# A change to a kernel

A Trainium2 kernel in raw Bass. Each change is traced through the code before it is run; then its result is given, and at the end why.

## The inputs

From the reference program:

~~~python
kernel_name = 'mk_decoder_postln_d1_seqx_r8_e9cbe8'
~~~

The reference program's inputs, by name, type and shape:

~~~text
x: float32 [8, 128, 128]
ctx_1024: float32 [8, 128, 128]
L0_attn_qkv_w: float32 [384, 128]
L0_attn_qkv_b: float32 [384]
L0_attn_proj_w: float32 [128, 128]
L0_attn_proj_b: float32 [128]
L0_attn_rel_emb: float32 [16, 199, 8]
L0_xattn_wq: float32 [128, 128]
L0_xattn_wk: float32 [128, 128]
L0_xattn_wv: float32 [128, 128]
L0_xattn_wo: float32 [128, 128]
L0_ffn_router_w: float32 [64, 128]
L0_ffn_correction_bias: float32 [64]
L0_ffn_up_w: float32 [64, 128, 64]
L0_ffn_down_w: float32 [64, 64, 128]
L0_ffn_shared_up_w: float32 [128, 256]
L0_ffn_shared_down_w: float32 [256, 128]
~~~

## The kernel

This version passes the check below. Parts that the changes do not touch are left out, as marked.

~~~python
from contextlib import ExitStack
import concourse.bass as bass
from concourse import mybir
F32 = mybir.dt.float32
BF16 = mybir.dt.bfloat16
F16 = mybir.dt.float16
F32R = mybir.dt.float32r
ALU = mybir.AluOpType
ACT = mybir.ActivationFunctionType
AX = mybir.AxisListType
NB, L, D = 8, 128, 128
H, HD = 16, 8
NG, GH = 4, 4
MAX_REL = 100
NREL = 2 * MAX_REL - 1
REL0 = L - MAX_REL
NEG = 1.0e8
CAUSAL = -1.0e30
SCALE = float(HD) ** -0.5
EPS = 1e-5
TINY = 1e-18
E, TOPK, EG, TOPG = 64, 8, 8, 4
ES = E // EG
IM = 64
NPAIR = E // 2
NSH = 2
ROUTE_SCALE = 2.5
HB = 4
HT = HB * L
NV = HD + 1
NU = NB * NG
STAGES = 2 * NU
LT = 2
LV = LT + 1
MOE0 = STAGES + 1
CH = NPAIR + NSH
ROOTS, ROOT_RING = 2, 5
ROOT_SETS = NPAIR // ROOTS
EARLY = 2 * ROOTS
LD = 4
STEPS = MOE0 + 2 * CH + LD
R = LD + 1
PARTS = 15
GATHERED, BACK, TURN, PROJ, LOG, NORM, TOKENS, USE = 6, 8, 9, 10, 11, 12, 13, 14
BATCHES = [(range(0, 2), 1.35), (range(2, 4), 2.7), (range(4, 6), 1.4), (range(6, 8), 1.4)]
ROUTE0 = [NG * (NB + seqs[-1]) + USE + 1 for seqs, _ in BATCHES]
ROUTE0[2] = NG * (2 * NB - 1) + TURN + 1
ROUTE0[3] = ROUTE0[2] + int((PARTS - 2) / BATCHES[2][1]) + 2
def part_step(q, part):
    return ROUTE0[q] + int(min(part, PARTS - 2) / BATCHES[q][1]) + (part == PARTS - 1)
ROOTS_AT = [part_step(q, PARTS - 1) for q in range(len(BATCHES))]
CT = [ROOTS_AT[1] + 1, ROOTS_AT[3] + 1]
def at_step(s, offset):
    B, rest = divmod(s - offset, NG)
    return B if rest == 0 and 0 <= B < 2 * NB else None
REPS = 4
ROWS = REPS * HD
RING = 3
REST2 = 2 * NB
BS, BX, BP, BO, BM, BN = (1, 4, 0), 2, (3, 7), 5, 6, 7
BH = (0, 1, 3, 4)
PREP_BANKS = [0, 1, 2, 3, 4, 6, 7]
TASKS = (["w_self", "x0", "x1", "q0", "q1", "rel", "k0", "k1", "v0", "v1", "w_cross", "ctx0", "ctx1",
# ... lines 64 to 66 left out
def by_vector(task):
    if task.startswith("bias"):
        i = 4 * int(task[4:])
        return i < REL0 or i >= MAX_REL
    return task in ("w_self", "rel", "v0", "v1")
def out_count(task, vector):
    return sum(by_vector(t) == vector for t in TASKS[:TASKS.index(task) + 1])
def piece(n):
    size = 2 * E * IM // NB
    return n // (NB // 2), slice(n % (NB // 2) * size, (n % (NB // 2) + 1) * size)
def h_bank(k):
    return (0, 1)[k % 2] if k < NSH + EARLY else BH[k % len(BH)]
def early_bank(c):
    return (3, 4)[c % 2]
def loads_of(n):
    return n // ROOT_RING + 1 - (n % ROOT_RING < EARLY // ROOTS)
def units_before(sets):
    f, m = sets // ROOT_SETS, sets % ROOT_SETS
    return f * CH + (NSH + m * ROOTS if m else 0)
def probs_by_vector(U):
    return U % 4 != 3 if U < NU else U % 4 == 0
def shifted_by_vector(U):
    return NU <= U < NU + 4 * NG and U % 2 == 1
def head_of(g, h4):
    return 4 * h4 + g
def probs_copied(U):
    v = probs_by_vector(U)
    return v, sum(probs_by_vector(n) == v for n in range(U + 1))
def decoder_layer(nc, x, ctx_in, qkv_w, qkv_b, proj_w, proj_b, rel_emb, wq, wk, wv, wo,
                  router_w, corr, up_w, down_w, sh_up, sh_down, out):
    with ExitStack() as ctx:
        def sb(name, shape, dt=F32):
            return ctx.enter_context(nc.sbuf_tensor(name, shape, dt))
        def sem(name):
            return ctx.enter_context(nc.semaphore(name))
        ps = [ctx.enter_context(nc.psum_tensor(f"bank{n}", [128, 512], F32)) for n in range(8)]
        with ExitStack() as first:
            def sb1(name, shape, dt=F32):
                return first.enter_context(nc.sbuf_tensor(name, shape, dt))
# ... lines 106 to 114 left out
        x2_hi = sb("x2_hi", [128, NB * L], F32R)
        x2_lo = sb("x2_lo", [128, NB * L], F32R)
        sh_hi = sb("sh_hi", [128, 2, NSH * 128], F32R)
        sh_lo = sb("sh_lo", [128, 2, NSH * 128], F32R)
        with ExitStack() as second:
            def sb2(name, shape, dt=F32):
                return second.enter_context(nc.sbuf_tensor(name, shape, dt))
# ... lines 122 to 134 left out
        unit = sb("unit", [128, 3, HT])
        unit_hi = sb("unit_hi", [128, R, HT], F32R)
        unit_lo = sb("unit_lo", [128, R, HT], F32R)
# ... lines 138 to 154 left out
        corr_row = sb("corr_row", [128, E])
# ... lines 156 to 169 left out
        q_dram, qc_dram = (nc.dram_tensor(f"{n}_dram", (2, D, NB * L), F32, kind="Internal").ap() for n in ("q", "qc"))
        k_dram, kc_dram = (nc.dram_tensor(f"{n}_dram", (REPS, D, NB * L), F32, kind="Internal").ap() for n in ("k", "kc"))
# ... lines 172 to 183 left out
        x2_t = x_t
        r_exp = sb("r_exp", [128, HB, E])
        r_one = sb("r_one", [128, HB, E])
        score = sb("score", [128, HB, E])
        biased = sb("biased", [128, HB, E])
        top_in = sb("top_in", [128, HB, EG, 8])
        gscore = sb("gscore", [128, HB, 16])
# ... lines 191 to 193 left out
        gkeep = sb("gkeep", [128, HB, EG])
        masked = sb("masked", [128, HB, E])
        etop = sb("etop", [128, HB, 8])
        erep = sb("erep", [128, HB, E])
        chosen = sb("chosen", [128, HB, E])
        weight = sb("weight", [128, HB, E])
        wsum = sb("wsum", [128, HB])
        wsum1 = sb("wsum1", [128, HB])
        wrec = sb("wrec", [128, HB])
        comb = sb("comb", [128, HB, E])
        comb_ln, root0, root_inv, root_sum = r_one, biased, erep, masked
        root = sb("root", [128, HB, E])
        root_t = q_lo[0:E, :]
        tiny_col = sb("tiny_col", [128, 1])
        root_dram = nc.dram_tensor("root_dram", (E, NB * L), F32, kind="Internal").ap()
# ... lines 209 to 217 left out
        ld = {n: sem(f"ld_{n}") for n in loads}
# ... lines 219 to 227 left out
        lo_ready = sem("lo_ready")
# ... lines 229 to 255 left out
        down_done = sem("down_done")
# ... lines 257 to 266 left out
        max_ready = sem("max_ready")
        pt_out_v = sem("pt_out_v")
        on_ready = sem("on_ready")
        mom_ready = sem("mom_ready")
        x_norm = sem("x_norm")
        exp_read = sem("exp_read")
        comb_ready = sem("comb_ready")
        root_ready = sem("root_ready")
        root_newton = sem("root_newton")
        hi_ready = sem("hi_ready")
        x2_split = sem("x2_split")
        ymom_ready = sem("ymom_ready")
        y_done = sem("y_done")
# ... lines 280 to 286 left out
        xt_out = sem("xt_out")
        qc_out = sem("qc_out")
        logit_exp = sem("logit_exp")
        ct_out = sem("ct_out")
# ... lines 291 to 295 left out
        def bank_of(task):
            return ps[PREP_BANKS[TASKS.index(task) % len(PREP_BANKS)]]
        def first_root_tiles(q):
            seqs = BATCHES[q][0]
            if q < 2:
                at = slice(seqs[0] % HB, seqs[0] % HB + len(seqs))
                return root0[:, at, :], root_inv[:, at, :]
            at = 2 * len(seqs) * E * (q - 2)
            return tuple(ps[BX][:, at + n * len(seqs) * E:at + (n + 1) * len(seqs) * E]
                         .rearrange("p (n e) -> p n e", e=E) for n in range(2))
        def routing_tiles(q):
            seqs = BATCHES[q][0]
            size = len(seqs)
            at = slice(seqs[0] % HB, seqs[0] % HB + size)
            if q < 2:
                return (r_one[:, at, :], score[:, at, :], weight[:, at, :], erep[:, at, :], root_inv[:, at, :],
                        gtop[:, at, :], grep[:, at, :], gkeep[:, at, :], wsum[:, at])
            bank, small = ps[BN], 3 * size * E
            wide = [bank[:, n * size * E:(n + 1) * size * E].rearrange("p (n e) -> p n e", e=E) for n in range(3)]
            narrow = [bank[:, small + a * size:small + (a + n) * size].rearrange("p (n e) -> p n e", e=n)
                      for a, n in ((0, 8), (8, 16), (24, EG))]
            return (wide[0], wide[1], wide[2], wide[0], wide[0], *narrow, bank[:, small + 32 * size:small + 33 * size])
        @block.sync
        def _(sp):
# ... lines 320 to 339 left out
            def keep(store, parts, what, cols, kept):
                for part in parts:
                    sp.dma_start(store[part, :, cols], what[:, cols]).then_inc(kept, 16)
# ... lines 343 to 356 left out
            def load_piece(n):
                if n >= 2:
                    sp.wait_ge(w_split, n - 1)
                way, cols = piece(n)
                if way == 0:
                    sp.dma_start(incoming[:, n % 2, :].rearrange("p (e i) -> p e i", i=IM),
                                 up_w[cols.start // IM:cols.stop // IM].rearrange("e d i -> d e i"))\
                        .then_inc(ld[f"piece{n % 2}"], 16)
                else:
                    sp.dma_start(incoming[:, n % 2, :].rearrange("p (c d) -> p c d", d=D),
                                 down_w.rearrange("(c e) i d -> (e i) c d", e=2)[:, cols.start // D:cols.stop // D])\
                        .then_inc(ld[f"piece{n % 2}"], 16)
# ... lines 369 to 386 left out
            for B in range(RING, 2 * NB):
# ... lines 388 to 397 left out
                if 0 <= B - 7 < NB:
                    b = B - 7
                    cols = slice(b * L, (b + 1) * L)
                    sp.wait_ge(qc_split, 2 * (b + 1))
                    keep(qc_dram, (0,), q_hi, cols, qc_kept[b % 2])
                    keep(qc_dram, (1,), q_lo, cols, qc_kept[b % 2])
                if 2 <= B - 7 < NB:
                    load_piece(B - 7)
            for f in range(2):
                cols = slice(f * HT, (f + 1) * HT)
                sp.wait_ge(ct_out, f + 1)
                sp.dma_start(root_dram[:, cols], root_t[:, cols]).then_inc(roots_kept, 16)
                if f == 0:
                    sp.wait_ge(w_split, NB)
# ... lines 412 to 429 left out
        def _(pool):
            chain = [0]
            def link(ins):
                chain[0] += 1
                ins.then_inc(pool_chain, 1)
                pool.wait_ge(pool_chain, chain[0])
            link(nc.gpsimd.memset(ident[:, :], 0.0))
            nc.gpsimd.affine_select(out=ident[:, :], in_=ident[:, :], compare_op=ALU.not_equal, fill=1.0,
                                    base=0, pattern=[[-1, 128]], channel_multiplier=1).then_inc(ident_made, 1)
            pool.wait_ge(ident_made, 1)
            nc.gpsimd.tensor_copy(identb[:, :], ident[:, :]).then_inc(pads_made, 1)
            nc.gpsimd.memset(tiny_col[:, :], TINY).then_inc(pads_made, 1)
            nc.gpsimd.memset(rel_t[:, :], 0.0).then_inc(pads_made, 1)
            nc.gpsimd.memset(v_aug[:, :, :, :, HD:NV], 1.0).then_inc(pads_made, 1)
# ... lines 444 to 466 left out
            nc.gpsimd.tensor_tensor(x_tok[:, :, :], x_tok[:, :, :],
                                    pb_row[:, :].unsqueeze(1).broadcast_to([128, NB, D]), ALU.add).then_inc(xb_made, 1)
            pool.wait_ge(task_done, TASKS.index(f"bias{L // 4 - 1}") + 1)
            nc.gpsimd.memset(k_bd2[:, :, :, :].bitcast(F32), 0.0).then_inc(zeroed, 1)
            pool.wait_ge(out_a, sum(not by_vector(t) for t in TASKS))
            pool.wait_ge(k_kept, 16 * REPS)
            nc.gpsimd.tensor_copy(k_hi[:, :].bitcast(F32R), kc_t[:, :]).then_inc(k_split, 1)
            pool.wait_ge(k_split, 2)
            nc.gpsimd.tensor_tensor(kc_t[:, :].bitcast(F32R), kc_t[:, :], k_hi[:, :], ALU.subtract).then_inc(k_split, 1)
            for B in range(2 * NB):
                if 0 <= B - 5 < NB:
                    b = B - 5
                    cols = slice(b * L, (b + 1) * L)
                    pool.wait_ge(qc_out, b + 1)
                    if b == 0:
                        pool.wait_ge(q_kept, 16 * 2)
                    nc.gpsimd.tensor_copy(q_hi[:, cols].bitcast(F32R), q_t[:, cols]).then_inc(qc_split, 1)
                    pool.wait_ge(qc_split, 2 * b + 1)
                    nc.gpsimd.tensor_tensor(q_lo[:, cols].bitcast(F32R), q_t[:, cols], q_hi[:, cols], ALU.subtract)\
                        .then_inc(qc_split, 1)
                if B >= NB:
                    b = B - NB
                    if b == 0:
                        pool.wait_ge(ld["sup"], 16)
                        pool.wait_ge(ld["sdn"], 16)
                        pool.wait_ge(scores_ready, NU)
                        pool.wait_ge(kc_kept, 16 * REPS)
                        nc.gpsimd.tensor_copy(sh_hi[:, :, :], shared[:, :, :]).then_inc(shared_high, 1)
                        pool.wait_ge(shared_high, 1)
                        nc.gpsimd.tensor_tensor(sh_lo[:, :, :], shared[:, :, :], sh_hi[:, :, :], ALU.subtract)
                    way, cols = piece(b)
                    pool.wait_ge(ld[f"piece{b % 2}"], 16 * (b // 2 + 1))
                    nc.gpsimd.tensor_copy(w_hi[:, way, cols], incoming[:, b % 2]).then_inc(w_high, 1)
                    pool.wait_ge(w_high, b + 1)
                    nc.gpsimd.tensor_tensor(w_lo[:, way, cols], incoming[:, b % 2], w_hi[:, way, cols],
                                            ALU.subtract).then_inc(w_split, 1)
            for k in range(-1, 2 * CH):
                if k in (-1, REST2):
                    for b in range(0 if k < 0 else HB, HB if k < 0 else NB):
                        cols = slice(b * L, (b + 1) * L)
                        pool.wait_ge(xt_out, NB + b + 1)
                        nc.gpsimd.tensor_tensor(x2_lo[:, cols], x2_t[:, cols], x2_hi[:, cols],
                                                ALU.subtract).then_inc(x2_split, 1)
                if k >= 0:
                    pool.wait_ge(hi_ready, k + 1)
                    if k >= R:
                        pool.wait_ge(down_done, k - R + 1)
                    nc.gpsimd.tensor_tensor(unit_lo[:, k % R], unit[:, k % 3], unit_hi[:, k % R],
                                            ALU.subtract).then_inc(lo_ready, 1)
        @block.tensor
        def _(pe):
            def start(task):
                n = TASKS.index(task)
                if n >= len(PREP_BANKS):
                    before = TASKS[n - len(PREP_BANKS)]
                    v = by_vector(before)
                    pe.wait_ge(out_v if v else out_a, out_count(before, v))
            def transposes(task, blocks, rows=128):
                start(task)
                for n, src in enumerate(blocks):
                    cols = src.shape[0]
                    last = nc.tensor.transpose(bank_of(task)[:, n * 128:n * 128 + cols], src, ident[0:cols, 0:cols])
                last.then_inc(task_done, 1)
            def project(task, w, src, half):
                start(task)
                nc.tensor.matmul(bank_of(task)[:, :], w, src[:, half * HT:(half + 1) * HT],
                                 start=True, stop=True).then_inc(task_done, 1)
            def values(task, w, src, half):
                start(task)
                for n in range(HB):
                    b = half * HB + n
                    last = nc.tensor.matmul(bank_of(task)[:, n * D:(n + 1) * D], src[:, b * L:(b + 1) * L], w,
                                            start=True, stop=True)
                last.then_inc(task_done, 1)
# ... lines 541 to 590 left out
            def product(bank, w, act, first, last):
                for n, (a, b) in enumerate(((0, 0), (1, 0), (0, 1))):
                    ins = nc.tensor.matmul(bank, w[a], act[b], start=(first and n == 0), stop=(last and n == 2),
                                           skip_group_check=True)
                return ins
# ... lines 596 to 615 left out
            def wait_probs(U):
                v, n = probs_copied(U)
                pe.wait_ge(pt_out_v if v else pt_out_a, n)
            def transpose_probs(U):
                pe.wait_ge(exp_done, U + 1)
                if U >= 2:
                    wait_probs(U - 2)
                for h4 in range(GH):
                    last = nc.tensor.transpose(ps[BP[U % 2]][:, h4 * L:(h4 + 1) * L],
                                               probs[:, U % 3, h4 * L:(h4 + 1) * L], ident[:, :])
                last.then_inc(probst_ready, 1)
            def values_of(U):
                B, g = U // NG, U % NG
                wait_probs(U)
                if g == 0 and B >= 1:
                    pe.wait_ge(ot_out, B)
                for h4 in range(GH):
                    last = nc.tensor.matmul(ps[BO][32 * h4:32 * h4 + NV, g * L:(g + 1) * L],
                                            v_aug[:, B // NB, B % NB, head_of(g, h4), :],
                                            probs_t[:, U % 3, h4 * L:(h4 + 1) * L], start=True, stop=True)
                last.then_inc(pv_done, 1)
            def read_tokens(B):
                pe.wait_ge(qc_out, B + 1) if B < NB else pe.wait_ge(logit_exp, B - NB + 1)
            def back(B):
                pe.wait_ge(ot_out, B + 1)
                if B >= 1:
                    pe.wait_ge(on_ready, B)
                if B >= 2:
                    read_tokens(B - 2)
                for g in range(NG):
                    last = nc.tensor.transpose(ps[BM][:, g * 128:(g + 1) * 128], o_t[:, B % 2, g * 128:(g + 1) * 128],
                                               ident[:, :])
                last.then_inc(back_ready, 1)
            def turn_outputs(B):
                pe.wait_ge(on_ready, B + 1)
                if B >= 1:
                    pe.wait_ge(mom_ready, B)
                nc.tensor.transpose(ps[BX][:, 0:128], o_norm[:, B % 2, :], ident[:, :]).then_inc(ont_ready, 1)
            def output_projection(B):
                pe.wait_ge(ont_out, B + 1)
                w = w_t[:, 3, :] if B < NB else wc_t[:, 3, :]
                nc.tensor.matmul(ps[BX][:, 0:D], on_t[:, B % 2, :], w, start=True, stop=True)\
                    .then_inc(proj_ready, 1)
            def turn_tokens(B):
                pe.wait_ge(x_norm, B + 1)
                src = (x1_tok if B < NB else x2_tok)[:, B % NB, :]
                pe.wait_ge(on_ready, min(B + 2, 2 * NB))
                nc.tensor.transpose(ps[BM][:, 0:D], src, ident[:, :]).then_inc(xt_ready, 1)
            def use_tokens(B):
                b = B % NB
                pe.wait_ge(xt_out, B + 1)
                if B < NB:
                    nc.tensor.matmul(ps[BM][:, 0:L], wc_t[:, 0, :], x1_t[:, b % 2, :], start=True, stop=True)\
                        .then_inc(q_ready, 1)
                else:
                    nc.tensor.matmul(ps[BM][:, 0:E], x2_t[:, b * L:(b + 1) * L], rw_t[:, :],
                                     start=True, stop=True).then_inc(logit_ready, 1)
            def turn_weights(f):
                pe.wait_ge(root_ready, 2 * (f + 1))
                if f == 0:
                    pe.wait_ge(exp_done, STAGES - 2)
                for n in range(HB):
                    last = nc.tensor.transpose(ps[(4, BN)[f]][0:E, n * L:(n + 1) * L], root[:, n, :], ident[:, :])
                last.then_inc(ct_ready, 1)
            def expert_up(k):
# ... lines 681 to 685 left out
                else:
                    pe.wait_ge(scaled_ready, k - len(BH) + 1)
                if c == -NSH:
                    pe.wait_ge(x2_split, (f + 1) * HB)
                if k == 0:
                    pe.wait_ge(w_split, 1)
# ... lines 692 to 699 left out
            def spread_root(c):
                if c == 0:
                    wait_probs(STAGES - 1)
                    pe.wait_ge(ct_out, 1)
                    pe.wait_ge(consts_made, 5)
                if c >= 2:
                    pe.wait_ge(root_copied, c - 1)
                nc.tensor.matmul(ps[early_bank(c)][:, :],
                                 pick[:, c, :], root_t[:, 0:HT], start=True, stop=True).then_inc(root_spread, 1)
            def expert_down(k):
                f, c = k // CH, k % CH - NSH
# ... lines 711 to 721 left out
            def turn_y(f):
                pe.wait_ge(y_out_t, f + 1)
                if f == 0:
                    pe.wait_ge(on_ready, 2 * NB)
                    read_tokens(2 * NB - 1)
                else:
                    pe.wait_ge(ymom_ready, 1)
                for n in range(HB):
                    last = nc.tensor.transpose(ps[BM][:, n * D:(n + 1) * D], y_t[:, n * L:(n + 1) * L], ident[:, :])
                last.then_inc(yback_ready, 1)
# ... lines 732 to 762 left out
        def _(act):
            chain = [0]
            def link(ins):
                chain[0] += 1
                ins.then_inc(a_chain, 1)
                act.wait_ge(a_chain, chain[0])
            act.preload_act_table_set("natural_log_exp_and_others")
            def done(task):
                act.wait_ge(task_done, TASKS.index(task) + 1)
                return bank_of(task)[:, :]
# ... lines 773 to 808 left out
            def exps(U):
                act.wait_ge(max_ready, U + 1)
                if shifted_by_vector(U):
                    nc.scalar.activation(probs[:, U % 3, :], probs[:, U % 3, :], ACT.Exp).then_inc(exp_done, 1)
                    return
                if U >= 3:
                    act.wait_ge(probst_ready, U - 2)
                for h4 in range(GH):
                    last = nc.scalar.activation(probs[:, U % 3, h4 * L:(h4 + 1) * L],
                                                ps[BS[U % 3]][:, h4 * L:(h4 + 1) * L], ACT.Exp,
                                                bias=neg_max[:, U % 4, h4:h4 + 1])
                last.then_inc(exp_done, 1)
            def probs_out(U):
                act.wait_ge(probst_ready, U + 1)
                if U >= 3:
                    act.wait_ge(pv_done, U - 2)
                nc.scalar.copy(probs_t[:, U % 3, :], ps[BP[U % 2]][:, :]).then_inc(pt_out_a, 1)
            def outputs_out(B):
                act.wait_ge(pv_done, NG * (B + 1))
                if B >= 2:
                    act.wait_ge(back_ready, B - 1)
                nc.scalar.copy(o_t[:, B % 2, :], ps[BO][:, :]).then_inc(ot_out, 1)
            def turned_out(B):
                act.wait_ge(ont_ready, B + 1)
                if B >= 2:
                    act.wait_ge(proj_ready, B - 1)
                nc.scalar.copy(on_t[:, B % 2, :], ps[BX][:, 0:128]).then_inc(ont_out, 1)
            def log_variance(B):
                act.wait_ge(mom_ready, B + 1)
                chain[0] += 1
                nc.scalar.activation(ln_var[:, B % 2], moments[:, B % 2, 1:2], ACT.Ln, bias=eps_col[:, :])\
                    .then_inc(a_chain, 1)
            def deviation(B):
                act.wait_ge(a_chain, chain[0])
                nc.scalar.activation(rstd[:, B % 2], ln_var[:, B % 2], ACT.Exp, scale=-0.5).then_inc(rstd_ready, 1)
            def tokens_out(B):
                act.wait_ge(xt_ready, B + 1)
                b = B % NB
                if 2 <= B < NB:
                    act.wait_ge(q_ready, B - 1)
                if B == NB:
                    act.wait_ge(task_done, len(TASKS))
                dst = x1_t[:, b % 2, :] if B < NB else x2_t[:, b * L:(b + 1) * L]
                if B >= NB:
                    nc.scalar.copy(x2_hi[:, b * L:(b + 1) * L], ps[BM][:, 0:D])
                nc.scalar.copy(dst, ps[BM][:, 0:D]).then_inc(xt_out, 1)
            def queries_out(B):
                b = B % NB
                if B < NB:
                    act.wait_ge(q_ready, b + 1)
                    if b == 0:
                        act.wait_ge(q_split, 1)
                    nc.scalar.copy(q_t[:, b * L:(b + 1) * L], ps[BM][:, 0:L]).then_inc(qc_out, 1)
                else:
                    act.wait_ge(logit_ready, b + 1)
                    if b in (HB, HB + 2):
                        act.wait_ge(exp_read, (b - HB) // 2 + 1)
                    nc.scalar.activation(r_exp[:, b % HB, :], ps[BM][:, 0:E], ACT.Exp, scale=-1.0)\
                        .then_inc(logit_exp, 1)
            def weights_out(f):
                act.wait_ge(ct_ready, f + 1)
                if f == 0:
                    for n in range(2):
                        act.wait_ge(qc_kept[n], 16 * 2 * (NB // 2))
                nc.scalar.copy(root_t[:, f * HT:(f + 1) * HT], ps[(4, BN)[f]][0:E, :]).then_inc(ct_out, 1)
            def first_roots(q):
                seqs = BATCHES[q][0]
                at = slice(seqs[0] % HB, seqs[0] % HB + len(seqs))
                act.wait_ge(comb_ready, q + 1)
                link(nc.scalar.activation(comb_ln[:, at, :], comb[:, at, :], ACT.Ln, bias=tiny_col[:, :]))
                base, inverse = first_root_tiles(q)
                nc.scalar.activation(base, comb_ln[:, at, :], ACT.Exp, scale=0.5)
                nc.scalar.activation(inverse, comb_ln[:, at, :], ACT.Exp, scale=-0.5).then_inc(root_newton, 1)
            def root_out(c):
                if c == 0:
                    act.wait_ge(w_split, NB)
                act.wait_ge(root_spread, c + 1)
                nc.scalar.copy(roots[:, c // ROOTS, c % ROOTS], ps[early_bank(c)][:, :]).then_inc(root_copied, 1)
            def squares(k):
                act.wait_ge(scaled_ready, k + 1)
                if k >= 3:
                    act.wait_ge(lo_ready, k - 2)
                if k >= R:
                    act.wait_ge(down_done, k - R + 1)
                nc.scalar.activation(unit[:, k % 3], scaled[:, k % 3], ACT.Square)
                nc.scalar.activation(unit_hi[:, k % R], scaled[:, k % 3], ACT.Square).then_inc(hi_ready, 1)
            def y_copy(f):
                act.wait_ge(down_done, (f + 1) * CH)
                if f == 1:
                    act.wait_ge(yback_ready, 1)
                nc.scalar.copy(y_t[:, :], ps[(BO, BN)[f]][:, :]).then_inc(y_out_t, 1)
            def y_deviation(f):
                act.wait_ge(ymom_ready, f + 1)
                link(nc.scalar.activation(y_ln[:, :], y_mom[:, :, 1], ACT.Ln, bias=eps_col[:, :]))
                nc.scalar.activation(y_rstd[:, :], y_ln[:, :], ACT.Exp, scale=-0.5).then_inc(yrstd_ready, 1)
            for s in range(STEPS):
                k = s - MOE0
                if at_step(s, TURN) is not None:
                    turned_out(at_step(s, TURN))
                if at_step(s, TOKENS) is not None:
                    tokens_out(at_step(s, TOKENS))
                if at_step(s, USE) is not None:
                    queries_out(at_step(s, USE))
                if s in ROOTS_AT:
                    first_roots(ROOTS_AT.index(s))
                if s - 1 in CT:
                    weights_out(CT.index(s - 1))
                if at_step(s, GATHERED) is not None:
                    outputs_out(at_step(s, GATHERED))
                if at_step(s, LOG) is not None:
                    log_variance(at_step(s, LOG))
                if 0 <= s - LT < STAGES and not probs_by_vector(s - LT):
                    probs_out(s - LT)
# ... lines 922 to 936 left out
        def _(dve):
            chain = [0]
            def link(ins):
                chain[0] += 1
                ins.then_inc(v_chain, 1)
                dve.wait_ge(v_chain, chain[0])
            def mark(ins):
                chain[0] += 1
                ins.then_inc(v_chain, 1)
            def settle():
                if chain[0]:
                    dve.wait_ge(v_chain, chain[0])
            def done(task):
                dve.wait_ge(task_done, TASKS.index(task) + 1)
                return bank_of(task)[:, :]
            nc.vector.memset(ps[BO][:, :], 0.0).then_inc(bank_zero, 1)
# ... lines 953 to 973 left out
            def spread_queries(c):
                if c >= 2:
                    dve.wait_ge(task_done, TASKS.index(f"bias{8 * (c - 1) - 1}") + 1)
                src = q_t[:, 32 * NB * c:32 * NB * (c + 1)].rearrange("p (i b) -> p i b", b=NB)
                for h in range(H):
                    last = nc.vector.tensor_scalar(q_spread[:, c % 2, :, h * NB:(h + 1) * NB], src,
                                                   head_mask[:, h:h + 1], None, ALU.mult)
                last.then_inc(spread_ready, 1)
            def values_out(half):
                nc.vector.tensor_tensor(v_aug[:, 0, half * HB:(half + 1) * HB, :, 0:HD],
                                        done(f"v{half}").rearrange("p (b h d) -> p b h d", b=HB, h=H),
                                        vb_row[:, :].rearrange("p (h d) -> p h d", h=H).unsqueeze(1)
                                        .broadcast_to([128, HB, H, HD]), ALU.add).then_inc(out_v, 1)
            def bias_out(n):
                nc.vector.tensor_tensor(pos[:, :, 4 * n:4 * n + 4], done(f"bias{n}").rearrange("p (i r) -> p r i", i=4),
                                        rel_mask[:, 4 * n:4 * n + 4].unsqueeze(1).broadcast_to([128, H * NB, 4]),
                                        ALU.add).then_inc(out_v, 1)
# ... lines 991 to 1021 left out
            def probs_out(U):
                dve.wait_ge(probst_ready, U + 1)
                if U >= 3:
                    dve.wait_ge(pv_done, U - 2)
                nc.vector.tensor_copy(probs_t[:, U % 3, :], ps[BP[U % 2]][:, :]).then_inc(pt_out_v, 1)
            def normalise(B):
                dve.wait_ge(back_ready, B + 1)
                if B >= 2:
                    dve.wait_ge(ont_ready, B - 1)
                o = ps[BM][:, :].rearrange("p (h c) -> p h c", h=H)
                link(nc.vector.reciprocal(rden[:, B % 2, :], o[:, :, HD]))
                nc.vector.tensor_tensor(o_norm[:, B % 2, :].rearrange("p (h g d) -> p g h d", h=GH, g=NG),
                                        o[:, :, 0:HD].rearrange("p (g h) d -> p g h d", g=NG),
                                        rden[:, B % 2, :].rearrange("p (g h) -> p g h", g=NG).unsqueeze(3)
                                        .broadcast_to([128, NG, GH, HD]), ALU.mult).then_inc(on_ready, 1)
            def residual(B):
                dve.wait_ge(proj_ready, B + 1)
                if B == 0:
                    dve.wait_ge(xb_made, 1)
                base = (x_tok if B < NB else x1_tok)[:, B % NB, :]
                link(nc.vector.tensor_tensor(res[:, B % 2, :], ps[BX][:, 0:D], base, ALU.add))
                link(nc.vector.bn_stats(stats[:, B % 2, :], res[:, B % 2, :]))
                nc.vector.bn_aggr(moments[:, B % 2, :], stats[:, B % 2, :]).then_inc(mom_ready, 1)
            def layer_norm(B):
                dve.wait_ge(rstd_ready, B + 1)
                dst = (x1_tok if B < NB else x2_tok)[:, B % NB, :]
                nc.vector.tensor_scalar(dst, res[:, B % 2, :], moments[:, B % 2, 0:1], rstd[:, B % 2, :],
                                        ALU.subtract, ALU.mult).then_inc(x_norm, 1)
            def route(q, part):
                seqs = BATCHES[q][0]
                size, first = len(seqs), seqs[0] % HB
                all_n = slice(first, first + size)
                settle()
                one, sig, weighted, kept, total, top, replaced, keep, sums = routing_tiles(q)
                if part == 0:
                    dve.wait_ge(logit_exp, seqs[-1] + 1)
                    dve.wait_ge(ld["corr"], 16)
                    if q == 2:
                        dve.wait_ge(pt_out_a, probs_copied(STAGES - 1)[1])
                    if q == 3:
                        dve.wait_ge(root_ready, q)
                    nc.vector.tensor_scalar(one, r_exp[:, all_n, :], 1.0, None, ALU.add).then_inc(exp_read, 1)
                if part == 1:
                    dve.wait_ge(exp_read, q + 1)
                    mark(nc.vector.reciprocal(sig, one))
                if part == 2:
                    mark(nc.vector.tensor_tensor(biased[:, all_n, :], sig,
                                                 corr_row[:, :].unsqueeze(1).broadcast_to([128, size, E]), ALU.add))
                if 3 <= part < 7:
                    for n in range(first, first + size):
                        for g in range(2 * (part - 3), 2 * (part - 2)):
                            last = nc.vector.max(top_in[:, n, g, :], biased[:, n, g * ES:(g + 1) * ES])
# ... lines 1074 to 1080 left out
                if part == 8:
                    for n in range(size):
                        last = nc.vector.match_replace(replaced[:, n, :], glist[:, first + n, :], gscore[:, first + n, :],
                                                       3.0e38)
                    mark(last)
                if part == 9:
                    link(nc.vector.tensor_tensor(keep, replaced[:, :, 0:EG], gscore[:, all_n, 0:EG], ALU.not_equal))
                    mark(nc.vector.tensor_tensor(
                        masked[:, all_n, :].rearrange("p n (g e) -> p (n g) e", g=EG),
                        biased[:, all_n, :].rearrange("p n (g e) -> p (n g) e", g=EG),
                        keep.rearrange("p n g -> p (n g)").unsqueeze(2).broadcast_to([128, size * EG, ES]),
                        ALU.mult))
                if part == 10:
                    for n in range(first, first + size):
                        last = nc.vector.max(etop[:, n, :], masked[:, n, :])
                    mark(last)
                if part == 11:
                    for n in range(size):
                        last = nc.vector.match_replace(kept[:, n, :], etop[:, first + n, :], masked[:, first + n, :],
                                                       3.0e38)
                    link(last)
                    mark(nc.vector.tensor_tensor(chosen[:, all_n, :], kept, masked[:, all_n, :], ALU.not_equal))
                if part == 12:
                    link(nc.vector.tensor_tensor(weighted, sig, chosen[:, all_n, :], ALU.mult))
                    mark(nc.vector.tensor_reduce(sums, weighted, AX.X, ALU.add))
                if part == 13:
                    link(nc.vector.tensor_scalar(wsum1[:, all_n], sums, 1e-20, None, ALU.add))
                    link(nc.vector.reciprocal(wrec[:, all_n], wsum1[:, all_n]))
                    if q >= 2:
                        dve.wait_ge(root_newton, q)
                    for n in range(size):
                        last = nc.vector.tensor_scalar(comb[:, first + n, :], weighted[:, n, :],
                                                       wrec[:, first + n:first + n + 1], ROUTE_SCALE,
                                                       ALU.mult, ALU.mult)
                    last.then_inc(comb_ready, 1)
                if part == 14:
                    base, inverse = first_root_tiles(q)
                    dve.wait_ge(root_newton, q + 1)
                    link(nc.vector.tensor_tensor(root_sum[:, all_n, :], comb[:, all_n, :], inverse, ALU.mult))
                    link(nc.vector.tensor_tensor(total, root_sum[:, all_n, :], base, ALU.add))
                    if q >= 2:
                        dve.wait_ge(ct_ready, 1)
                    nc.vector.scalar_tensor_tensor(root[:, all_n, :], total, 0.5, chosen[:, all_n, :],
                                                   ALU.mult, ALU.mult).then_inc(root_ready, 1)
            def units(k):
                f, c = k // CH, k % CH - NSH
                dve.wait_ge(h_ready, k + 1)
                if k >= 3:
                    dve.wait_ge(hi_ready, k - 2)
                h = ps[h_bank(k)][:, :]
                if c >= 0:
# ... lines 1132 to 1138 left out
                else:
                    ins = nc.vector.tensor_scalar(scaled[:, k % 3], h, 0.0, None, ALU.max)
                ins.then_inc(scaled_ready, 1)
            def y_residual(f, part):
                if part == 1:
                    for n in range(HB):
# ... lines 1145 to 1155 left out
            def y_norm(f):
                dve.wait_ge(yrstd_ready, f + 1)
                for n in range(HB):
                    last = nc.vector.tensor_scalar(y_out[:, f * HB + n, :], y_res[:, n, :], y_mom[:, n, 0:1],
                                                   y_rstd[:, n:n + 1], ALU.subtract, ALU.mult)
                last.then_inc(y_done, 1)
# ... lines 1162 to 1188 left out
_INS = ["x", "ctx_1024", "L0_attn_qkv_w", "L0_attn_qkv_b", "L0_attn_proj_w", "L0_attn_proj_b", "L0_attn_rel_emb",
        "L0_xattn_wq", "L0_xattn_wk", "L0_xattn_wv", "L0_xattn_wo", "L0_ffn_router_w", "L0_ffn_correction_bias",
        "L0_ffn_up_w", "L0_ffn_down_w", "L0_ffn_shared_up_w", "L0_ffn_shared_down_w"]
def kernel(**inputs):
# ... lines 1193 to 1198 left out
    for name in _INS:
        a = _np.ascontiguousarray(inputs[name])
        arrays[f"in_{name}"] = a
        args.append(nc.dram_tensor(f"in_{name}", a.shape, _mybir.dt.from_np(a.dtype), kind="ExternalInput").ap())
    args.append(nc.dram_tensor("out_0", (NB, L, D), F32, kind="ExternalOutput").ap())
# ... lines 1204 to 1207 left out
~~~

## The check

Each version is built for the chip and then run in the instruction-level simulator with its race detector on. The run must end, and the outputs must be finite and agree with the reference within bounds. A version can fail by a data race, a semaphore race, a deadlock, NaN or inf, wrong values, a read of memory that it has not written, or a refusal by the build. The simulator fills memory that was never written with NaN and refuses most reads of bytes that still belong to an earlier tile.

## Change 1, to the kernel above

~~~diff
--- before.py
+++ after.py
@@ -36,7 +36,7 @@
 CH = NPAIR + NSH
 ROOTS, ROOT_RING = 2, 5
 ROOT_SETS = NPAIR // ROOTS
-EARLY = 2 * ROOTS
+EARLY = ROOTS
 LD = 4
 STEPS = MOE0 + 2 * CH + LD
 R = LD + 1
@@ -83,6 +83,7 @@
 def units_before(sets):
     f, m = sets // ROOT_SETS, sets % ROOT_SETS
     return f * CH + (NSH + m * ROOTS if m else 0)
+PIECES_AT = {NB + 1: (2,), NB + 2: (3,), NB + 3: (4, 5), NB + 4: (6,), NB + 5: (7,)}
 def probs_by_vector(U):
     return U % 4 != 3 if U < NU else U % 4 == 0
 def shifted_by_vector(U):
@@ -270,6 +271,16 @@
         mom_ready = sem("mom_ready")
         x_norm = sem("x_norm")
         exp_read = sem("exp_read")
+        one_made = sem("one_made")
+        sig_made = sem("sig_made")
+        biased_made = sem("biased_made")
+        keep_made = sem("keep_made")
+        masked_made = sem("masked_made")
+        chosen_made = sem("chosen_made")
+        weight_made = sem("weight_made")
+        wrec_made = sem("wrec_made")
+        comb_made = sem("comb_made")
+        root_made = sem("root_made")
         comb_ready = sem("comb_ready")
         root_ready = sem("root_ready")
         root_newton = sem("root_newton")
@@ -401,8 +412,8 @@
                     sp.wait_ge(qc_split, 2 * (b + 1))
                     keep(qc_dram, (0,), q_hi, cols, qc_kept[b % 2])
                     keep(qc_dram, (1,), q_lo, cols, qc_kept[b % 2])
-                if 2 <= B - 7 < NB:
-                    load_piece(B - 7)
+                for n in PIECES_AT.get(B, ()):
+                    load_piece(n)
             for f in range(2):
                 cols = slice(f * HT, (f + 1) * HT)
                 sp.wait_ge(ct_out, f + 1)
@@ -500,19 +511,54 @@
                     pool.wait_ge(w_high, b + 1)
                     nc.gpsimd.tensor_tensor(w_lo[:, way, cols], incoming[:, b % 2], w_hi[:, way, cols],
                                             ALU.subtract).then_inc(w_split, 1)
-            for k in range(-1, 2 * CH):
-                if k in (-1, REST2):
-                    for b in range(0 if k < 0 else HB, HB if k < 0 else NB):
-                        cols = slice(b * L, (b + 1) * L)
-                        pool.wait_ge(xt_out, NB + b + 1)
-                        nc.gpsimd.tensor_tensor(x2_lo[:, cols], x2_t[:, cols], x2_hi[:, cols],
-                                                ALU.subtract).then_inc(x2_split, 1)
-                if k >= 0:
-                    pool.wait_ge(hi_ready, k + 1)
-                    if k >= R:
-                        pool.wait_ge(down_done, k - R + 1)
-                    nc.gpsimd.tensor_tensor(unit_lo[:, k % R], unit[:, k % 3], unit_hi[:, k % R],
-                                            ALU.subtract).then_inc(lo_ready, 1)
+            def tokens_low(b):
+                cols = slice(b * L, (b + 1) * L)
+                pool.wait_ge(xt_out, NB + b + 1)
+                nc.gpsimd.tensor_tensor(x2_lo[:, cols], x2_t[:, cols], x2_hi[:, cols],
+                                        ALU.subtract).then_inc(x2_split, 1)
+            def route_share(q):
+                seqs = BATCHES[q][0]
+                size = len(seqs)
+                at = slice(seqs[0], seqs[0] + size)
+                pool.wait_ge(logit_exp, seqs[-1] + 1)
+                pool.wait_ge(ld["corr"], 16)
+                nc.gpsimd.tensor_scalar(r_one[:, at, :], r_exp[:, at, :], 1.0, None, ALU.add).then_inc(one_made, 1)
+                pool.wait_ge(sig_made, q + 1)
+                nc.gpsimd.tensor_tensor(biased[:, at, :], score[:, at, :],
+                                        corr_row[:, :].unsqueeze(1).broadcast_to([128, size, E]), ALU.add)\
+                    .then_inc(biased_made, 1)
+                pool.wait_ge(keep_made, q + 1)
+                pool.wait_ge(biased_made, q + 1)
+                nc.gpsimd.tensor_tensor(masked[:, at, :].rearrange("p n (g e) -> p (n g) e", g=EG),
+                                        biased[:, at, :].rearrange("p n (g e) -> p (n g) e", g=EG),
+                                        gkeep[:, at, :].rearrange("p n g -> p (n g)").unsqueeze(2)
+                                        .broadcast_to([128, size * EG, ES]), ALU.mult).then_inc(masked_made, 1)
+                pool.wait_ge(chosen_made, q + 1)
+                nc.gpsimd.tensor_tensor(weight[:, at, :], score[:, at, :], chosen[:, at, :], ALU.mult)\
+                    .then_inc(weight_made, 1)
+                pool.wait_ge(wrec_made, q + 1)
+                pool.wait_ge(weight_made, q + 1)
+                nc.gpsimd.tensor_tensor(comb[:, at, :], weight[:, at, :],
+                                        wrec[:, at].unsqueeze(2).broadcast_to([128, size, E]), ALU.mult)\
+                    .then_inc(comb_made, 1)
+                base, inverse = first_root_tiles(q)
+                pool.wait_ge(root_newton, q + 1)
+                link(nc.gpsimd.tensor_tensor(root_sum[:, at, :], comb[:, at, :], inverse, ALU.mult))
+                link(nc.gpsimd.tensor_tensor(inverse, root_sum[:, at, :], base, ALU.add))
+                nc.gpsimd.tensor_tensor(root[:, at, :], inverse, chosen[:, at, :], ALU.mult).then_inc(root_made, 1)
+            for q in range(2):
+                for b in BATCHES[q][0]:
+                    tokens_low(b)
+                route_share(q)
+            for k in range(2 * CH):
+                if k == REST2:
+                    for b in range(HB, NB):
+                        tokens_low(b)
+                pool.wait_ge(hi_ready, k + 1)
+                if k >= R:
+                    pool.wait_ge(down_done, k - R + 1)
+                nc.gpsimd.tensor_tensor(unit_lo[:, k % R], unit[:, k % 3], unit_hi[:, k % R],
+                                        ALU.subtract).then_inc(lo_ready, 1)
         @block.tensor
         def _(pe):
             def start(task):
@@ -671,7 +717,7 @@
                     nc.tensor.matmul(ps[BM][:, 0:E], x2_t[:, b * L:(b + 1) * L], rw_t[:, :],
                                      start=True, stop=True).then_inc(logit_ready, 1)
             def turn_weights(f):
-                pe.wait_ge(root_ready, 2 * (f + 1))
+                pe.wait_ge((root_made, root_ready)[f], 2)
                 if f == 0:
                     pe.wait_ge(exp_done, STAGES - 2)
                 for n in range(HB):
@@ -862,7 +908,7 @@
                 else:
                     act.wait_ge(logit_ready, b + 1)
                     if b in (HB, HB + 2):
-                        act.wait_ge(exp_read, (b - HB) // 2 + 1)
+                        act.wait_ge(one_made, (b - HB) // 2 + 1)
                     nc.scalar.activation(r_exp[:, b % HB, :], ps[BM][:, 0:E], ACT.Exp, scale=-1.0)\
                         .then_inc(logit_exp, 1)
             def weights_out(f):
@@ -870,11 +916,11 @@
                 if f == 0:
                     for n in range(2):
                         act.wait_ge(qc_kept[n], 16 * 2 * (NB // 2))
-                nc.scalar.copy(root_t[:, f * HT:(f + 1) * HT], ps[(4, BN)[f]][0:E, :]).then_inc(ct_out, 1)
+                nc.scalar.mul(root_t[:, f * HT:(f + 1) * HT], ps[(4, BN)[f]][0:E, :], (0.5, 1.0)[f]).then_inc(ct_out, 1)
             def first_roots(q):
                 seqs = BATCHES[q][0]
                 at = slice(seqs[0] % HB, seqs[0] % HB + len(seqs))
-                act.wait_ge(comb_ready, q + 1)
+                act.wait_ge(comb_made if q < 2 else comb_ready, q % 2 + 1)
                 link(nc.scalar.activation(comb_ln[:, at, :], comb[:, at, :], ACT.Ln, bias=tiny_col[:, :]))
                 base, inverse = first_root_tiles(q)
                 nc.scalar.activation(base, comb_ln[:, at, :], ACT.Exp, scale=0.5)
@@ -907,12 +953,12 @@
                     turned_out(at_step(s, TURN))
                 if at_step(s, TOKENS) is not None:
                     tokens_out(at_step(s, TOKENS))
+                if s - 1 in CT:
+                    weights_out(CT.index(s - 1))
                 if at_step(s, USE) is not None:
                     queries_out(at_step(s, USE))
                 if s in ROOTS_AT:
                     first_roots(ROOTS_AT.index(s))
-                if s - 1 in CT:
-                    weights_out(CT.index(s - 1))
                 if at_step(s, GATHERED) is not None:
                     outputs_out(at_step(s, GATHERED))
                 if at_step(s, LOG) is not None:
@@ -1053,18 +1099,24 @@
                 all_n = slice(first, first + size)
                 settle()
                 one, sig, weighted, kept, total, top, replaced, keep, sums = routing_tiles(q)
-                if part == 0:
+                shared_out = q < 2
+                if part == 0 and not shared_out:
                     dve.wait_ge(logit_exp, seqs[-1] + 1)
-                    dve.wait_ge(ld["corr"], 16)
                     if q == 2:
                         dve.wait_ge(pt_out_a, probs_copied(STAGES - 1)[1])
+                        dve.wait_ge(root_made, 2)
                     if q == 3:
-                        dve.wait_ge(root_ready, q)
+                        dve.wait_ge(root_ready, 1)
                     nc.vector.tensor_scalar(one, r_exp[:, all_n, :], 1.0, None, ALU.add).then_inc(exp_read, 1)
-                if part == 1:
-                    dve.wait_ge(exp_read, q + 1)
+                if part == 1 and shared_out:
+                    dve.wait_ge(one_made, q + 1)
+                    nc.vector.reciprocal(sig, one).then_inc(sig_made, 1)
+                if part == 1 and not shared_out:
+                    dve.wait_ge(exp_read, q - 1)
                     mark(nc.vector.reciprocal(sig, one))
-                if part == 2:
+                if part == 3 and shared_out:
+                    dve.wait_ge(biased_made, q + 1)
+                if part == 2 and not shared_out:
                     mark(nc.vector.tensor_tensor(biased[:, all_n, :], sig,
                                                  corr_row[:, :].unsqueeze(1).broadcast_to([128, size, E]), ALU.add))
                 if 3 <= part < 7:
@@ -1084,13 +1136,19 @@
                                                        3.0e38)
                     mark(last)
                 if part == 9:
-                    link(nc.vector.tensor_tensor(keep, replaced[:, :, 0:EG], gscore[:, all_n, 0:EG], ALU.not_equal))
+                    ins = nc.vector.tensor_tensor(keep, replaced[:, :, 0:EG], gscore[:, all_n, 0:EG], ALU.not_equal)
+                    if shared_out:
+                        ins.then_inc(keep_made, 1)
+                        return
+                    link(ins)
                     mark(nc.vector.tensor_tensor(
                         masked[:, all_n, :].rearrange("p n (g e) -> p (n g) e", g=EG),
                         biased[:, all_n, :].rearrange("p n (g e) -> p (n g) e", g=EG),
                         keep.rearrange("p n g -> p (n g)").unsqueeze(2).broadcast_to([128, size * EG, ES]),
                         ALU.mult))
                 if part == 10:
+                    if shared_out:
+                        dve.wait_ge(masked_made, q + 1)
                     for n in range(first, first + size):
                         last = nc.vector.max(etop[:, n, :], masked[:, n, :])
                     mark(last)
@@ -1099,13 +1157,24 @@
                         last = nc.vector.match_replace(kept[:, n, :], etop[:, first + n, :], masked[:, first + n, :],
                                                        3.0e38)
                     link(last)
-                    mark(nc.vector.tensor_tensor(chosen[:, all_n, :], kept, masked[:, all_n, :], ALU.not_equal))
+                    ins = nc.vector.tensor_tensor(chosen[:, all_n, :], kept, masked[:, all_n, :], ALU.not_equal)
+                    if shared_out:
+                        ins.then_inc(chosen_made, 1)
+                        return
+                    mark(ins)
                 if part == 12:
-                    link(nc.vector.tensor_tensor(weighted, sig, chosen[:, all_n, :], ALU.mult))
+                    if shared_out:
+                        dve.wait_ge(weight_made, q + 1)
+                    else:
+                        link(nc.vector.tensor_tensor(weighted, sig, chosen[:, all_n, :], ALU.mult))
                     mark(nc.vector.tensor_reduce(sums, weighted, AX.X, ALU.add))
                 if part == 13:
                     link(nc.vector.tensor_scalar(wsum1[:, all_n], sums, 1e-20, None, ALU.add))
                     link(nc.vector.reciprocal(wrec[:, all_n], wsum1[:, all_n]))
+                    if shared_out:
+                        nc.vector.tensor_scalar(wrec[:, all_n], wrec[:, all_n], ROUTE_SCALE, None, ALU.mult)\
+                            .then_inc(wrec_made, 1)
+                        return
                     if q >= 2:
                         dve.wait_ge(root_newton, q)
                     for n in range(size):
@@ -1113,7 +1182,7 @@
                                                        wrec[:, first + n:first + n + 1], ROUTE_SCALE,
                                                        ALU.mult, ALU.mult)
                     last.then_inc(comb_ready, 1)
-                if part == 14:
+                if part == 14 and not shared_out:
                     base, inverse = first_root_tiles(q)
                     dve.wait_ge(root_newton, q + 1)
                     link(nc.vector.tensor_tensor(root_sum[:, all_n, :], comb[:, all_n, :], inverse, ALU.mult))
~~~

### Trace

1. The diff, in order.
 - `EARLY` goes from 4 to 2; it feeds `h_bank` and `loads_of`.
 - `PIECES_AT` changes when SP loads pieces 2..7 into `incoming`.
 - Ten new semaphores appear, `one_made` to `root_made`.
 - Pool: the k = -1 block becomes `tokens_low` and `route_share(q)` for q = 0, 1, which touch `r_one`, `biased`, `masked`, `weight`, `comb`, `root_sum` and `root`.
 - PE: `turn_weights` waits on `root_made` or `root_ready`.
 - ACT: `queries_out` waits on `one_made`, `weights_out` scales by 0.5 or 1.0, `first_roots` picks its semaphore, and `weights_out` moves ahead of `queries_out`.
 - DVE: `route` drops the shared parts for q < 2 and waits for Pool.

2. `EARLY`. `h_bank(4)` and `h_bank(5)` were (0,1)[k%2] = 0, 1; now they are BH[0], BH[1] = 0, 1. k = 6, 7 give 3, 4 both times, so the banks do not move. `loads_of(0)` stays 0 and `loads_of(1)` becomes 1, which fits one set produced on chip. The bank waits inside `expert_up` are partly left out, so nothing is charged to them.

3. `PIECES_AT`. Does a reload overtake its reader? `load_piece(n)` waits for `w_split` n-1, and `w_split` reaches n-1 after piece n-2, the last user of slot n%2. Can SP block Pool?
 - Piece 5 at B = 11 wants `w_split` 4, from Pool's B = 11, which needs `qc_out` 7 (step 4·6+14 = 38) and piece 3, loaded at SP's B = 10.
 - Piece 6 wants `w_split` 5, from Pool's B = 12 and `qc_out` 8 (step 42).
 - Piece 7 at B = 13 wants `w_split` 6, which needs piece 5, already issued.

 The printed waits form no cycle. SP's other waits in that loop are left out.

4. Values and operands. Pool touches only SBUF for q < 2, as `first_root_tiles(q)` gives `root0` and `root_inv` there; a PSUM operand would be illegal on GpSimd. `comb` = weight · (wrec · 2.5) is the old product. `root` loses its 0.5 and `weights_out(0)` restores it. For f = 1 the DVE still multiplies by 0.5 and the factor is 1.0.

5. Reuse by q = 2. Its `biased`, `chosen`, `comb`, `wrec` and `root_sum` slots 0:2 were last read by Pool. Part 0 waits `root_made` 2, which follows the linked Pool chain. `corr_row` is covered through the same chain. Counts: `exp_read` is 1 for q = 2 and 2 for q = 3, against waits of q-1; `root_ready` is 1 then 2; `comb_ready` is 1 then 2 against q%2+1. `r_exp` slots are rewritten at b = 4 after `one_made` 1, and at b = 6 after `one_made` 2. These agree.

6. Read-after-write across Pool instructions: `weight` is waited with `weight_made`, `biased` with `biased_made`, and `root_sum` and `inverse` with `link`. The Trainium skill's GPSIMD page says consecutive Pool instructions are not a barrier between the cores; here each dependent pair has a wait.

7. Now the order of the new handshakes. Step numbers, from `part_step`:
 - `ROUTE0[0]` = 4·(8+1)+14+1 = 51 and `ROUTE0[1]` = 4·(8+3)+15 = 59.
 - q = 0, rate 1.35: part 1 at 51, part 3 at 53, part 9 at 57, part 10 at 58, part 11 at 51+8 = 59, part 12 at 59, part 13 at 51+int(9.63) = 60, part 14 at 61.
 - q = 1, rate 2.7: parts 0, 1 and 2 at 59 (int(0.37) = int(0.74) = 0), part 13 at 63, part 14 at 64.

 So the two batches overlap: q = 1 opens at step 59 while q = 0 still has part 13 at step 60.

8. Pool's program order is `tokens_low(0)`, `tokens_low(1)`, all of `route_share(0)`, then `tokens_low(2)`, `tokens_low(3)`, `route_share(1)`. The first batch runs: `one_made` 1, wait `sig_made` 1 (DVE step 51), `biased_made` 1, wait `keep_made` 1 (step 57), `masked_made` 1, wait `chosen_made` 1 (step 59), `weight_made` 1, then `pool.wait_ge(wrec_made, q + 1)` for value 1.

9. Does the DVE reach that increment? `wrec_made` is raised only in part 13, at step 60. At step 59 the DVE executes q = 1, part 1: `dve.wait_ge(one_made, q + 1)`, value 2. The second increment of `one_made` is the first compute instruction of `route_share(1)`. It lies behind Pool's wait for `wrec_made` 1.
 - DVE, step 59: waits `one_made` ≥ 2, value 1.
 - Pool, in `route_share(0)`: waits `wrec_made` ≥ 1, value 0.

 Neither can move. Whichever batch goes first inside step 59, part 13 of q = 0 is a step later. If q = 1 goes first, Pool stops earlier, at `chosen_made` 1, with the same result.

10. Could another route release it? `one_made` and `wrec_made` each have one producer in the printed code. Pool would also need `root_newton` 1, which ACT raises in `first_roots(0)` at step 61 after `comb_made` 1; that is a second edge of the same kind, as ACT's softmax steps need `max_ready` from the stalled DVE. The former code let q = 0 and q = 1 interleave because both ran, except for ACT's roots, on the DVE in step order; the Pool share serialises them. `BATCHES` is untouched by the diff. The DVE step loop is among the left-out lines, but `ROOTS_AT` places ACT's half with the same `part_step`, and `ROUTE0` fixes the overlap.

11. Remaining places. ACT's move: at step 66 `weights_out(0)` precedes `queries_out` for B = 13 (4·13+14 = 66). It needs `ct_ready` 1, hence `root_made` 2, from `first_roots(1)` at step 64. That order has no cycle of its own, but it is never reached. PE's `expert_up(0)` would wait for `x2_split` 4, also behind the stalled Pool.

12. Weighing: buffers, counts and factors hold up. The wait cycle between DVE at step 59 and Pool inside `route_share(0)` does not depend on timing, and no race or wrong value seen comes earlier. The forecast is a deadlock: DVE waits for `one_made` 2 while Pool waits for `wrec_made` 1. The left-out DVE loop is the only reservation.

Verdict before the run: it deadlocks (chance of passing: 6 in 100).

### Result

The version deadlocked.

~~~text
DeadlockException: Deadlock detected!
simulate(): machine quiescent with 6 timeline(s) still parked — deadlock:
  Core 0: DVE waits for PL, PL waits for DVE.
  Core 0: DVE is stuck at I-4611 (Reciprocal, kernel.py:1113): one_made (Sem181) is 1 and must be >= 2. PL I-495 (TensorScalarPtr, kernel.py:525) would add 1, but comes 8 instructions after I-481, where PL is stuck.
  Core 0: PL is stuck at I-481 (EventSemaphore, just before kernel.py:541): wrec_made (Sem188) is 0 and must be >= 1. DVE I-4628 (TensorScalarPtr, kernel.py:1175) would add 1, but comes 9 instructions after I-4611, where DVE is stuck; 1 more instruction would add to it.
  Core 0: SP is stuck at I-246 (DMACopy, kernel.py:420): ct_out (Sem208) is 0 and must be >= 1. ACT I-3591 (Activation, kernel.py:919) would add 1, but comes 51 instructions after I-3518, where ACT is stuck; 1 more instruction would add to it.
  Core 0: ACT is stuck at I-3518 (EventSemaphore, just before kernel.py:863): max_ready (Sem175) is 60 and must be >= 61. DVE I-4615 (TensorReduce, kernel.py:1066) would add 1, but comes 2 instructions after I-4611, where DVE is stuck; 3 more instructions would add to it.
  Core 0: PE is stuck at I-2141 (EventSemaphore, just before kernel.py:699): on_ready (Sem177) is 13 and must be >= 14. DVE I-4620 (TensorTensor, kernel.py:1079) would add 1, but comes 5 instructions after I-4611, where DVE is stuck; 2 more instructions would add to it.
~~~

## Trying a fix

Step 9 found this: DVE I-4611 waits for `one_made` 2 at step 59; PL I-481 waits for `wrec_made` 1, due at step 60. `BATCHES[0]` must finish part 13 earlier. Separately, step 2 left open whether `expert_up(4)` and `expert_up(5)` keep their wait for banks 0 and 1.

~~~diff
--- before.py
+++ after.py
@@ -43,5 +43,5 @@
 PARTS = 15
 GATHERED, BACK, TURN, PROJ, LOG, NORM, TOKENS, USE = 6, 8, 9, 10, 11, 12, 13, 14
-BATCHES = [(range(0, 2), 1.35), (range(2, 4), 2.7), (range(4, 6), 1.4), (range(6, 8), 1.4)]
+BATCHES = [(range(0, 2), 1.75), (range(2, 4), 2.7), (range(4, 6), 1.4), (range(6, 8), 1.4)]
 ROUTE0 = [NG * (NB + seqs[-1]) + USE + 1 for seqs, _ in BATCHES]
 ROUTE0[2] = NG * (2 * NB - 1) + TURN + 1
@@ -732,4 +732,6 @@
                 else:
                     pe.wait_ge(scaled_ready, k - len(BH) + 1)
+                if NSH + EARLY <= k < NSH + len(BH):
+                    pe.wait_ge(scaled_ready, k - 1)
                 if c == -NSH:
                     pe.wait_ge(x2_split, (f + 1) * HB)
~~~

Rate 1.75 puts part 13 of q = 0 at step 58 and `first_roots(0)` at 59, which ACT had passed when DVE parked, so Pool can reach `one_made` 2. The added wait orders k = 4 and 5 after `units(2)` and `units(3)`, which read banks 0 and 1. Left-out uses of `EARLY` and handshakes never reached may still hide a fault; passing is somewhat more likely than failing. Chance of passing: 62 in 100.

The patched version passed the check.

The pass confirms that rate 1.75 removes the wait cycle; the patched version was not run on a chip. It keeps the Pool share and gives up the wider spacing of batch 0's parts. The added `scaled_ready` wait was not tested alone: it guesses at the left-out start of `expert_up`, and is order that no run shows to be needed. That ACT had passed step 59 likewise rests on left-out lines. The try's word "must" is too strict: by the printed code, opening batch 1 after batch 0's last handshakes would also break this cycle, though that was not run.

## Why change 1 failed

The deciding rule comes from the code and the message: each engine takes its waits in program order, so a batch that Pool takes second gets nothing from it until the first batch's last handshake is served. In the original kernel the batches overlapped too, but DVE did the whole of `route` except ACT's roots, so no Pool order stood between them.

A chip would be harmed as well: the Trainium skill's page on debugging hangs names unsatisfiable semaphore waits as a cause of hangs.

The trace in hindsight. The forecast of the trace was right: steps 7 and 9 decided the case, and both hold.

Steps 7, 9 and 12 leaned on the left-out DVE step loop, inferred from `ROOTS_AT`; the result agrees with that order. Step 9 left open which batch goes first inside step 59. Pool was past its wait for `chosen_made` 1, so part 11 of batch 0 had been issued before part 1 of batch 1. Step 10's remark on `max_ready` is confirmed by ACT's entry.

Step 2 left the bank waits in `expert_up` aside. The patched version adds one there, so its pass does not tell whether the left-out lines were enough. Step 3's timing of the pieces is supported by the pass as far as the simulator goes.

To carry over. When parts of a step-scheduled loop move to an engine that handles batches one after another, compute the step of each batch's last handshake on every engine that serves it (here also ACT's `root_newton`) and of the next batch's first wait. If the next batch's wait comes first, check whether the other engine can post it yet.
